# A change to a kernel

A Trainium2 kernel in raw Bass. Each change is traced through the code before it is run; then its result is given, and at the end why.

## The inputs

From the reference program:

~~~python
kernel_name = 'mk_prb_d1_jaxref_r8_7908f4'
~~~

The reference program's inputs, by name, type and shape:

~~~text
L0_attn_x: float32 [16, 512, 128]
L0_attn_Wqkv: float32 [384, 128]
L0_attn_Wout: float32 [128, 128]
L0_ffn_Wq: float32 [128, 128]
L0_ffn_Wk_c: float32 [128, 32]
L0_ffn_Wv_c: float32 [128, 32]
L0_ffn_Wk: float32 [32, 128]
L0_ffn_Wv: float32 [32, 128]
L0_ffn_Wo: float32 [128, 128]
L0_ffn_W_shared_in: float32 [128, 512]
L0_ffn_W_shared_out: float32 [256, 128]
L0_ffn_W1_shared: float32 [128, 512]
L0_ffn_W2_experts: float32 [8, 256, 128]
L0_ffn_Wg_gate: float32 [128, 2]
L0_ffn_We_gate: float32 [128, 8]
L0_ffn_group_bias: float32 [2]
L0_ffn_expert_bias: float32 [8]
L0_ffn_norm1_w: float32 [128]
L0_ffn_norm2_w: float32 [128]
~~~

## The kernel

This version passes the check below. Parts that the changes do not touch are left out, as marked.

~~~python
from contextlib import ExitStack
import numpy as np
import concourse.bass as bass
from concourse import mybir
ALU = mybir.AluOpType
ACT = mybir.ActivationFunctionType
AX = mybir.AxisListType
F32 = mybir.dt.float32
BF16 = mybir.dt.bfloat16
B, S, D = 16, 512, 128
H, DH = 16, 8
NT = S // 128
E, G, EPG = 8, 2, 4
NL = G + E
TERMS = 6
HROWS = TERMS * DH
MROWS = 3
HALF = 64
QK_PARTS = HALF + HROWS + MROWS
Q_PART = [0, 1, 0, 1, 2, 0]
K_PART = [0, 0, 1, 1, 0, 2]
VALUE_AT = 3
UNIT = H * NT
SHIFT_FREED = ((-2, -1, 0), (-1, 0, -2))
SCALE = float(1.0 / np.sqrt(DH))
FLOOR = float(np.exp(np.float32(-50.0)))
CEILING = float(np.exp(np.float32(50.0)))
EPS_DEN, EPS_LN, EPS_RMS = 1e-6, 1e-5, 1e-6
PLAIN, ROPE = 0, 1
QK_DMAS = TERMS * 4
VW = 48
DEN = 8 * S // 128
EVEN = [("v0", [1]), ("x1T", [3]), ("max_rope1", [5]), ("v1", [8]), ("gates", [11]), ("up0", [13]), ("down0", [18]),
        ("up1", [21]), ("down1", [26]), ("up2", [28]), ("down2", [33]), ("up3", [36]), ("down3", [41]),
        ("shared_out", [45]), ("max_plain0", [49]), ("y_plain", [53])]
ODD = [("xnT", [0]), ("q_plain", [4]), ("k_plain", [9]), ("max_plain1", [11]), ("exp0", [14]), ("exp1", [17]),
       ("exp2", [21]), ("exp3", [25]), ("exp4", [29]), ("exp5", [33]), ("exp6", [37]), ("y_rope", [40]),
       ("exp7", [46]), ("max_rope0", [50]), ("q_rope", [53]), ("k_rope", [57])]
TABLE = {"even": EVEN, "odd": ODD}
LAG = {"x1T": -2, "gates": -2, "max_rope1": -1, "y_plain": -1, "max_plain0": 0, "shared_out": -2, "v0": 0, "v1": 0,
       "xnT": 1, "q_plain": 1, "max_plain1": 0, "k_plain": 1, "y_rope": -1, "max_rope0": 0, "q_rope": 1, "k_rope": 1}
O_LAG = {"o_plain1": -1, "o_rope0": -1, "o_rope1": -1, "o_plain0": 0}
LAG |= {f"exp{n}": -2 for n in range(8)}
LAG |= {f"{w}{n}": -2 for n in range(4) for w in ("up", "down")}
AT = {"merge": 40, "invert": 28, "hi0": 8, "hi1": 11, "mid0": 11, "mid1": 24, "copy1": 18, "copy0": 52, "z": 26,
      "shares": 34, "top": 27, "square_x1": 45, "scale_x1": 53, "square_out": 5, "scale_out": 16, "stats": 36,
      "moments": 49, "act_x1T": 0, "act_max_rope1": 0, "act_up": 0, "act_max_plain0": 1, "act_v": 0,
      "act_max_plain1": 0, "act_xnT": 1, "act_q_plain": 1, "act_q_plain_2": 4, "act_k_plain": 0,
      "act_k_plain_2": 2, "dve_exp": 0, "act_max_rope0": 0, "dve_gates": 0, "dve_up": 2, "dve_down": 1,
      "dve_y_plain": 1, "dve_shared_out": 0, "dve_q_plain": 2, "dve_k_plain": 1, "dve_y_rope": 3, "dve_job": 1}
ORDER = [name for name, _ in EVEN + ODD]
LAST_BANKS = {"up0": 1, "down0": 2, "up1": 3, "down1": 4, "up2": 5, "down2": 6, "up3": 7, "shared_out": 1}
FIRST_LOOP, LAST_LOOP = 3, B - 2
def live(b, lag):
    return not isinstance(b, int) or 0 <= b + lag < B
def side_bank(b, job):
    if job[:3] == "exp" and b == B:
        return 1 + int(job[3:]) % 3
    if b == B + 1 and job[:3] == "exp":
        return 2 + int(job[3:]) % 6
    if b == B + 1 and job in LAST_BANKS:
        return LAST_BANKS[job]
    return 0
def uses_of_banks():
    used, seen = [0] * 8, {}
    for b in range(-1, B + 3):
        for job in ORDER:
            if live(b, LAG[job]):
                bank = side_bank(b, job)
                seen[b, job] = used[bank]
                used[bank] += 1
    return seen
SIDE_USES = uses_of_banks()
def side_uses(b, job):
    return SIDE_USES[b, job]
def cnt(b, lag, per, k):
    return b * per + (lag * per + k)
def need(eng, semaphore, value):
    if not isinstance(value, int) or value > 0:
        eng.wait_ge(semaphore, value)
def after(step, job, quarters=1):
    return dict(TABLE[step])[job][-1] + quarters
def score_bank(a, t):
    return (t + a) % 3
def shift_bank(a, t):
    return (t + 1 - a) % 3
def score_half(i):
    return i // 4 % 2
def shift_half(i):
    return 1 - i // 4 % 2
def jobs_at(step, t):
    return [name for name, at in TABLE[step] if t in at]
def layer_kernel(nc, x, wq, wkcT, wk, wvcT, wvp, wvr, wo, w_up, w_out, w2, w_gate, bias, norms, consts, out):
    ctx = ExitStack()
    with ctx:
        def sb(name, shape, dt=F32):
            return ctx.enter_context(nc.sbuf_tensor(name, shape, dt))
        def sem(name):
            return ctx.enter_context(nc.semaphore(name))
        score_ps = ctx.enter_context(nc.psum_tensor("score_ps", [128, 3, 512], F32))
        shift_ps = ctx.enter_context(nc.psum_tensor("shift_ps", [128, 3, 512], F32))
        o_ps = ctx.enter_context(nc.psum_tensor("o_ps", [128, 512], F32))
        side_ps = ctx.enter_context(nc.psum_tensor("side_ps", [128, 1, 512], F32))
        wq_raw = sb("wq_raw", [128, 3, 128])
        wq_sb = sb("wq_sb", [128, 3, 128])
        wkr_sb = sb("wkr_sb", [128, 128])
        wv_sb = sb("wv_sb", [128, 2, 128])
        wo_sb = sb("wo_sb", [128, 2, 128])
        w_up_sb = sb("w_up_sb", [128, 8, 128])
        w_out_sb = sb("w_out_sb", [128, 2, 128])
        w2_sb = sb("w2_sb", [128, 2, E * 128])
        w_gate_sb = sb("w_gate_sb", [128, NL])
        bias_sb = sb("bias_sb", [128, NL])
        norm_sb = sb("norm_sb", [128, 2, 128])
        const_sb = sb("const_sb", [128, 128 + 2 * S])
        ident = const_sb[:, 0:128]
        cos = const_sb[:, 128:128 + S]
        sin = const_sb[:, 128 + S:128 + 2 * S]
        ident_bf = sb("ident_bf", [128, 128], BF16)
        minus_half = sb("minus_half", [128, NT])
        rank0 = sb("rank0", [128, NT, EPG])
        qt = [sb(f"qt{a}", [QK_PARTS, H // 2, S], BF16) for a in range(2)]
        kt = [sb(f"kt{a}", [QK_PARTS, H // 2, S], BF16) for a in range(2)]
        vt = [sb(f"vt{a}", [128, NT, H // 2, VW]) for a in range(2)]
        v_stage = sb("v_stage", [128, NT, 2, 128])
        q_parts = [sb(f"q_parts{a}", [128, 3, S], BF16) for a in range(2)]
        k_parts = [sb(f"k_parts{a}", [128, 3, S], BF16) for a in range(2)]
        q_rest = sb("q_rest", [128, S])
        k_rest = sb("k_rest", [128, S])
        roped = sb("roped", [128, 2, S])
        turned = sb("turned", [128, 2, S])
        swung = sb("swung", [128, 2, S])
        weights = sb("weights", [128, 8, NT, S])
        factors = weights[0:32, 0, :, :].rearrange("p t n -> p (t n)")
        wkcT_sb, wvcT_sb, wvr_sb = (factors[:, 128 * n:128 * n + 128] for n in range(3))
        wk_sb = factors[:, 384:512]
        ones_f32 = weights[0:MROWS, 1, :, :].rearrange("p t n -> p (t n)")
        ones_row = ones_f32.bitcast(BF16).rearrange("p (h n) -> p h n", h=H // 2)
        negmax = sb("negmax", [128, 2, NT, 8])
        max_rest = sb("max_rest", [128, NT, 8])
        max_parts = sb("max_parts", [128, 2, NT, 24], BF16)
        max_rows = sb("max_rows", [24, 2, S], BF16)
        o_sb = sb("o_sb", [128, S])
        den = sb("den", [128, 2, DEN])
        inv_den = sb("inv_den", [128, 2, DEN])
        o_rows = nc.dram_tensor("o_rows", (128, S), F32, kind="Internal").ap()
        inv_rows = nc.dram_tensor("inv_rows", (H, S), F32, kind="Internal").ap()
        inv_wide = sb("inv_wide", [128, S])
        heads_raw = sb("heads_raw", [128, S])
        headsT = sb("headsT", [128, S])
        x_in = sb("x_in", [128, NT, 128])
        stats = sb("stats", [128, NT, 6])
        moments = sb("moments", [128, NT, 2])
        ln_var = sb("ln_var", [128, NT])
        ln_rstd = sb("ln_rstd", [128, NT])
        xn_new = sb("xn_new", [128, NT, 128])
        xn_mid = sb("xn_mid", [128, NT, 128])
        xn_old = sb("xn_old", [128, NT, 128])
        xnT = sb("xnT", [128, S])
        res_new = sb("res_new", [128, NT, 128])
        res_old = sb("res_old", [128, NT, 128])
        x1 = sb("x1", [128, NT, 128])
        out_sb = sb("out_sb", [128, NT, 128])
        sums = sb("sums", [128, 2, NT])
        rms = sb("rms", [128, 2, NT])
        x1T = sb("x1T", [128, S])
        tanh = sb("tanh", [128, S])
        square = tanh[:, :].rearrange("p (t c) -> p t c", t=NT)
        others = sb("others", [128, NT, 128])
        hidden = sb("hidden", [128, 4, S])
        logits = sb("logits", [128, NT, NL])
        in_group = sb("in_group", [128, 2, NT, 1])
        gap = sb("gap", [128, NT, 1])
        low = sb("low", [128, NT, 1])
        sel0 = sb("sel0", [128, NT, EPG])
        sel1 = sb("sel1", [128, NT, EPG])
        top = sb("top", [128, NT, 1])
        z = sb("z", [128, NT, 1 + EPG])
        ez = sb("ez", [128, NT, 1 + EPG])
        total = sb("total", [128, NT, 2])
        share = sb("share", [128, NT, 2])
        prob = sb("prob", [128, NT, EPG])
        above = [sb(f"above{s}", [128, NT, EPG - s]) for s in range(1, EPG)]
        rank = sb("rank", [128, NT, EPG])
        gate = sb("gate", [128, NT, E])
        loaded_first = sem("loaded_first")
        loaded = sem("loaded")
        ones_made = sem("ones_made")
        wq_made = sem("wq_made")
        kt_ones = sem("kt_ones")
        ready = sem("ready")
        passed = sem("passed")
        product = sem("product")
        merged = sem("merged")
        x_landed = sem("x_landed")
        stats_done = sem("stats_done")
        moments_done = sem("moments_done")
        var_done = sem("var_done")
        rstd_done = sem("rstd_done")
        xn_done = sem("xn_done")
        mid_landed = sem("mid_landed")
        old_landed = sem("old_landed")
        hi_done = [sem("hi_plain"), sem("hi_rope")]
        mid_done = [sem("mid_plain"), sem("mid_rope")]
        lo_done = [sem("lo_plain"), sem("lo_rope")]
        rope_done = sem("rope_done")
        rope_rest = sem("rope_rest")
        v_placed = [sem("v_plain"), sem("v_rope")]
        qk_landed = [[sem(f"qk{a}{g}") for g in range(2)] for a in range(2)]
        scored = sem("scored")
        max_taken = sem("max_taken")
        max_hi = sem("max_hi")
        max_r = sem("max_r")
        max_mid = sem("max_mid")
        max_split = sem("max_split")
        max_landed = [sem("max_plain"), sem("max_rope")]
        shifted = sem("shifted")
# ... lines 218 to 250 left out
        def table_rows(col, d0):
            by_d = consts[0:DH * 4, col:col + S].rearrange("(dd d0 g) n -> dd d0 g n", d0=2, g=4)
            return by_d[:, d0, 0, :].unsqueeze(1).broadcast_to([DH // 2, 16, S])
        def partners_apart(w, d0):
            return w.rearrange("p (c dd d0 g) -> p d0 dd g c", c=4, dd=DH // 2, d0=2)[:, d0]
        def half_of(w, d0):
            return w[:, 64 * d0:64 * d0 + 64].rearrange("p (dd g c) -> p dd g c", dd=DH // 2, g=4)
        FIRST_LOADS = ((const_sb[:, 0:128], consts[:, 0:128]), (wq_raw[:], wq[:, 0:3, :]))
        LOADS = ((wkcT_sb, wkcT), (wk_sb, wk[:, 0, :]), (wvcT_sb, wvcT), (wvr_sb, wvr), *((dst[64 * d0:64 * d0 + 64, :], table_rows(col, d0 ^ partner))
# ... lines 260 to 263 left out
        READY = 1 + EPG + 2
        ONES = 16 * 4
        ROUTE_A, ROUTE_B = 9, 19
        QK_ALL = 16 * QK_DMAS
        def stand(eng):
            eng.sem_inc(passed, 1)
        def full(eng, b, job):
            eng.wait_ge(side_full[side_bank(b, job)], side_uses(b, job) + 1)
        def free(b, job):
            return side_free[side_bank(b, job)]
        def taken(eng, b, job):
            if live(b, LAG[job]):
                eng.wait_ge(side_free[side_bank(b, job)], side_uses(b, job) + 1)
        def bank(b, job):
            at = side_bank(b, job)
            if at == 0:
                return side_ps[:, 0, :]
            if at < 4:
                return score_ps[:, at - 1, :]
            return shift_ps[:, at - 4, :] if at < 7 else o_ps[:, :]
        def tiles(ap):
            return ap.rearrange("p (t c) -> p t c", t=NT)
        def norms_done(b, lag, which):
            if isinstance(b, int):
                n = sum(live(c, -3) + live(c, -1) for c in range(-1, b))
                return n + (live(b, -3) if which == 0 else 0)
            head = sum(live(c, -3) + live(c, -1) for c in range(-1, FIRST_LOOP))
            return (b + (-FIRST_LOOP)) * 2 + (head + (1 if which == 0 else 0))
        def all_steps(eng, even, odd, after_first=None):
            for b in range(-1, B + 3):
                even(b)
                odd(b)
                if b == -1 and after_first:
                    after_first()
        def place_term(eng, a, gh, t, ab, is_q):
            row, c = HALF * ab + 8 * t, 2 * gh + ab
            to, parts, part = (qt, q_parts, Q_PART) if is_q else (kt, k_parts, K_PART)
            eng.dma_start(to[a][row:row + 8, 4 * gh:4 * gh + 4, :],
                          parts[a][c:128:4, part[t], :]).then_inc(qk_landed[a][gh], 16)
# ... lines 303 to 315 left out
            def hold(semaphore, value):
                if not isinstance(value, int) or value > 0:
                    sp.wait_ge(semaphore, value)
                    stand(sp)
            def place_qk(b, lag, a, gh):
                if not live(b, lag):
                    return
                for s in (hi_done[a], mid_done[a], lo_done[a]):
                    hold(s, cnt(b, lag, 2, 2))
                if not isinstance(b, int) or b + lag > 0:
                    hold(shifted, cnt(b, lag - 1, 2 * UNIT, UNIT * a + UNIT // 2 * (gh + 1)))
                for t in range(TERMS):
                    for ab in range(2):
                        place_term(sp, a, gh, t, ab, True)
                        if not (b + lag == 0 and a == PLAIN):
                            place_term(sp, a, gh, t, ab, False)
            def place_max(b, job):
                lag, a, gh = LAG[job], int(job[4:-1] == "rope"), int(job[-1])
                if live(b, lag):
                    taken(sp, b, job)
                    stand(sp)
                    for ab in range(2):
                        row = HALF * ab + HROWS
                        sp.dma_start(qt[a][row:row + MROWS, 4 * gh:4 * gh + 4, :],
                                     max_rows[12 * ab:12 * ab + 12, gh, :]).then_inc(max_landed[a], 16)
# ... lines 341 to 348 left out
                    sp.dma_start(o_rows, o_sb[:]).then_inc(o_out, 16)
                    hold(o_out, cnt(b, lag, 64, 16 * (2 * a + gh + 1)))
                    by_head = o_rows.rearrange("(r c) n -> r c n", c=16)
                    sp.dma_start(den[:, gh, :], by_head[:, DH, :].rearrange("r (p n) -> r p n", n=DEN)).then_inc(den_moved, 16)
                    sp.dma_start(heads_raw[64 * gh:64 * gh + 64, :], by_head[:, 0:DH, :]).then_inc(rows_moved, 16)
            def widen(b, a):
                if live(b, -1):
                    hold(inv_done, cnt(b, -1, 2, a + 1))
                    hold(inv_back, cnt(b, -1, 32, 16 * a))
                    sp.dma_start(inv_rows.rearrange("(g h) (p n) -> (h p) g n", g=2, n=DEN), inv_den[:])\
                        .then_inc(inv_out, 16)
                    hold(inv_out, cnt(b, -1, 32, 16 * (a + 1)))
                    hold(normed, cnt(b, -1, 2, a))
                    sp.dma_start(inv_wide[:], inv_rows.unsqueeze(1).broadcast_to([H, DH, S]))\
                        .then_inc(inv_back, 16)
            def swing(b, n):
                if live(b, 1):
                    taken(sp, b, ("q_rope", "k_rope")[n])
                    stand(sp)
                    hold(rope_done, cnt(b, 1, 2, 0))
                    for d0 in range(2):
                        sp.dma_start(swung[64 * d0:64 * d0 + 64, n, :],
                                     turned[64 * (1 - d0):64 * (1 - d0) + 64, n, :]).then_inc(swung_landed[n], 16)
            def even(b):
                place_qk(b, 0, PLAIN, 1)
                place_max(b, "max_rope1")
                if live(b, -1):
                    taken(sp, b + (-1), "y_rope")
                    stand(sp)
                    hold(mid_landed, cnt(b, -1, 16, 16))
                    sp.dma_start(xn_old[:], xn_mid[:]).then_inc(old_landed, 16)
                move_o(b, "o_plain1")
                if live(b, 0):
                    hold(old_landed, cnt(b, -1, 16, 16))
                    hold(xn_done, cnt(b, 0, NT, NT))
                    sp.dma_start(xn_mid[:], xn_new[:]).then_inc(mid_landed, 16)
                if live(b, 1) and live(b, 0):
                    hold(xn_done, cnt(b, 1, NT, 0))
                    sp.dma_start(x_in[:], x[b + 1]).then_inc(x_landed, 16)
                widen(b, PLAIN)
                if live(b, -3):
                    hold(final_done, cnt(b, -3, 1, 1))
                    sp.dma_start(out[b + (-3)], out_sb[:]).then_inc(stored, 16)
                if live(b, -2):
                    hold(final_done, cnt(b, -2, 1, 0))
                    taken(sp, b + (-1), "y_plain")
                    stand(sp)
                    sp.dma_start(res_old[:], res_new[:]).then_inc(res_moved, 16)
                if live(b, -1):
                    hold(res_moved, cnt(b, -1, 16, 0))
                    sp.dma_start(res_new[:], x[b + (-1)]).then_inc(res_landed, 16)
                place_qk(b, 0, ROPE, 0)
                place_max(b, "max_plain0")
                move_o(b, "o_rope0")
            def odd(b):
                place_qk(b, 0, ROPE, 1)
                place_max(b, "max_plain1")
                move_o(b, "o_rope1")
                widen(b, ROPE)
                place_qk(b, 1, PLAIN, 0)
                place_max(b, "max_rope0")
                move_o(b, "o_plain0")
                swing(b, 0)
                swing(b, 1)
            all_steps(sp, even, odd)
            sp.wait_ge(stored, 16 * B)
        @block.tensor
        def _(pe):
            pe.wait_ge(loaded_first, 16 * len(FIRST_LOADS))
            def merge_weights():
                pe.wait_ge(loaded, 16 * len(LOADS))
                to = o_ps[:, :]
                pe.matmul(to[:, 0:128], wkcT_sb[:, :], wk_sb[:, :], start=True, stop=True)
                pe.matmul(to[:, 128:256], wvcT_sb[:, :], wvr_sb[:, :], start=True, stop=True).then_inc(product, 1)
                pe.wait_ge(merged, 4)
            def score(b, a, t):
                if not live(b, 0):
                    return
                i, tile = t // 4, t % 4
                if i % 8 == 0 and tile == 0:
                    pe.wait_ge(qk_landed[a][i // 8], cnt(b, 0, QK_ALL, QK_ALL))
                last = (-1, 0, -2)[t] if a == PLAIN and t < 3 else t - 2
                need(pe, max_taken, cnt(b, 0, 2 * UNIT, UNIT * a + last))
                row, slot = HALF * score_half(i), 4 * (i // 8) + i % 4
                pe.matmul(score_ps[:, score_bank(a, t), :],
                          qt[a][row:row + HROWS, slot, 128 * tile:128 * tile + 128],
                          kt[a][row:row + HROWS, slot, :], start=True, stop=True).then_inc(scored, 1)
            def shift(b, lag, a, t):
                if not live(b, lag):
                    return
                i, tile = t // 4, t % 4
                if isinstance(b, int) and b == 0 and a == PLAIN and t == 0:
                    pe.wait_ge(kt_ones, ONES)
                if i % 8 == 0 and tile == 0:
                    pe.wait_ge(max_landed[a], cnt(b, lag, 64, 32 * (i // 8 + 1)))
                need(pe, weighed, cnt(b, lag, 2 * UNIT, UNIT * a + SHIFT_FREED[a][t] if t < 3 else UNIT * a + t - 2))
                row, slot = HALF * shift_half(i), 4 * (i // 8) + i % 4
                pe.matmul(shift_ps[:, shift_bank(a, t), :],
                          kt[a][row:row + HROWS + MROWS, slot, 128 * tile:128 * tile + 128],
                          qt[a][row:row + HROWS + MROWS, slot, :], start=True, stop=True).then_inc(shifted, 1)
            def value(b, lag, a, quad, tile):
                if not live(b, lag):
                    return
                if tile == 0:
                    if a == PLAIN:
                        pe.wait_ge(clip_pool, cnt(b, lag, 16, 4 * quad + 4))
                    else:
                        pe.wait_ge(weighed, cnt(b, lag, 2 * UNIT, UNIT + 16 * (quad + 1)))
                    if quad == 0:
                        pe.wait_ge(v_placed[a], cnt(b, lag, 2, 4))
                    if quad % 2 == 0:
                        need(pe, o_copied, cnt(b, lag, 4, 2 * a + quad // 2))
                ab = shift_half(4 * quad)
                for j in range(4):
                    mm = pe.matmul(o_ps[32 * j:32 * j + 32, :],
                                   vt[a][:, tile, 4 * (quad // 2) + j, 16 * ab:16 * ab + 32],
                                   weights[:, 4 * (quad % 2) + j, tile, :],
                                   start=(quad % 2 == 0 and tile == 0), stop=(quad % 2 == 1 and tile == 3))
                mm.then_inc(valued, 1)
            def side(b, job):
                lag = LAG[job]
                if not live(b, lag):
                    return
                to, at = bank(b, job), side_bank(b, job)
                if at and side_uses(b, job) == 0:
                    if at < 4:
                        pe.wait_ge(max_taken, 2 * UNIT * B)
                    elif at < 7:
                        pe.wait_ge(weighed, 2 * UNIT * B)
                    else:
                        pe.wait_ge(o_copied, 4 * B)
                need(pe, side_free[at], side_uses(b, job))
                def turn(src, n=128):
                    for tile in range(NT):
                        mm = pe.transpose(to[0:n, 128 * tile:128 * tile + 128], src(tile), ident)
                    mm.then_inc(side_full[at], 1)
                if job[:4] == "max_":
                    a, gh = int(job[4:-1] == "rope"), int(job[-1])
                    pe.wait_ge(max_split, cnt(b, lag, 4, 2 * a + gh + 1))
                    for tile in range(NT):
                        mm = pe.transpose(to.bitcast(BF16)[0:24, 128 * tile:128 * tile + 128],
                                          max_parts[:, gh, tile, :], ident_bf[:, :])
                    mm.then_inc(side_full[at], 1)
                elif job[:2] == "y_":
                    a = int(job == "y_rope")
                    pe.wait_ge(normed, cnt(b, lag, 2, a + 1))
                    for tile in range(NT):
                        mm = pe.matmul(to[:, 128 * tile:128 * tile + 128], headsT[:, 128 * tile:128 * tile + 128],
                                       wo_sb[:, a, :], start=True, stop=True)
                    mm.then_inc(side_full[at], 1)
                elif job == "xnT":
                    pe.wait_ge(xn_done, cnt(b, lag, NT, NT))
                    turn(lambda tile: xn_new[:, tile, :])
                elif job in ("q_plain", "k_plain", "q_rope", "k_rope"):
                    if job[1:] == "_plain":
                        taken(pe, b, "xnT")
                    if isinstance(b, int) and b == -1 and job == "q_plain":
                        pe.wait_ge(wq_made, 6)
                    w = {"q_plain": wq_sb[:, 0, :], "k_plain": wq_sb[:, 1, :], "q_rope": wq_sb[:, 2, :], "k_rope": wkr_sb[:, :]}[job]
                    pe.matmul(to, w, xnT[:, :], start=True, stop=True).then_inc(side_full[at], 1)
                elif job in ("v0", "v1"):
                    for j in range(2):
                        tile = 2 * int(job[1]) + j
                        mm = pe.matmul(to[:, 256 * j:256 * j + 256], xnT[:, 128 * tile:128 * tile + 128],
                                       wv_sb[:, :, :].rearrange("p a c -> p (a c)"), start=True, stop=True)
                    mm.then_inc(side_full[at], 1)
                elif job == "x1T":
                    pe.wait_ge(x1_done, cnt(b, lag, 1, 1))
                    turn(lambda tile: x1[:, tile, :])
                elif job == "gates":
                    taken(pe, b, "x1T")
                    for tile in range(NT):
                        mm = pe.matmul(to[:, NL * tile:NL * tile + NL], x1T[:, 128 * tile:128 * tile + 128],
                                       w_gate_sb[:, :], start=True, stop=True)
                    mm.then_inc(side_full[at], 1)
                elif job[:2] == "up" or job[:4] == "down":
                    w = 2 * int(job[-1]) + int(job[0] == "d")
                    pe.matmul(to, w_up_sb[:, w, :], x1T[:, :], start=True, stop=True).then_inc(side_full[at], 1)
                elif job == "shared_out":
                    taken(pe, b, "down3")
                    for tile in range(NT):
                        for c in range(2):
                            mm = pe.matmul(to[:, 128 * tile:128 * tile + 128],
                                           hidden[:, c, 128 * tile:128 * tile + 128], w_out_sb[:, c, :],
                                           start=(c == 0), stop=(c == 1))
                    mm.then_inc(side_full[at], 1)
                else:
                    n = int(job[3:])
                    tile, e = n // 2, n % 2
                    for c in range(2):
                        mm = pe.matmul(to, hidden[:, 2 + c, 128 * tile:128 * tile + 128],
                                       w2_sb[:, c, 512 * e:512 * e + 512], start=(c == 0), stop=(c == 1))
                    mm.then_inc(side_full[at], 1)
            def step(b, which):
                for t in range(UNIT):
                    i = t // 4
                    unit, k = divmod(i + 11, 16)
                    if which == "even":
                        score(b, PLAIN, t)
                        shift(b, -1, ROPE, t)
                        if t % 4 == VALUE_AT:
                            value(b, -1, (PLAIN, ROPE)[unit], k // 4, k % 4)
                    else:
                        if t == AT["merge"] and isinstance(b, int) and b == -1:
                            merge_weights()
                        score(b, ROPE, t)
                        shift(b, 0, PLAIN, t)
                        if t % 4 == VALUE_AT:
                            value(b, unit - 1, (ROPE, PLAIN)[unit], k // 4, k % 4)
                    for job in jobs_at(which, t):
                        side(b, job)
            all_steps(pe, lambda b: step(b, "even"), lambda b: step(b, "odd"))
        @block.scalar
        def _(act):
            def weigh(b, lag, a, t):
                if not live(b, lag):
                    return
                i, tile = t // 4, t % 4
                if i % 4 == 0:
                    need(act, valued, cnt(b, lag, 32, 16 * a + 4 * (i // 4) - 7 + tile))
                act.wait_ge(shifted, cnt(b, lag, 2 * UNIT, UNIT * a + t + 1))
                act.activation(weights[:, i % 8, tile, :], shift_ps[:, shift_bank(a, t), :], ACT.Exp,
                               scale=SCALE).then_inc(weighed, 1)
            def copy_max(b, job):
                lag, a, gh = LAG[job], int(job[4:-1] == "rope"), int(job[-1])
                if live(b, lag):
                    full(act, b, job)
                    need(act, max_landed[1 - a], cnt(b, lag + a - 1, 64, 32 * (gh + 1)))
                    act.activation(max_rows[:, gh, :], bank(b, job).bitcast(BF16)[0:24, 0:S],
                                   ACT.Copy).then_inc(free(b, job), 1)
            def copy_o(b, job):
                lag, a, gh = O_LAG[job], int(job[2:-1] == "rope"), int(job[-1])
                if live(b, lag):
                    act.wait_ge(valued, cnt(b, lag, 32, 16 * a + 8 * (gh + 1)))
                    need(act, o_out, cnt(b, lag, 64, 16 * (2 * a + gh)))
                    act.activation(o_sb[:, :], o_ps[:, :], ACT.Copy).then_inc(o_copied, 1)
            def copy_side(b, job, dst):
                if live(b, LAG[job]):
                    full(act, b, job)
                    act.activation(dst, bank(b, job), ACT.Copy).then_inc(free(b, job), 1)
            def scale(b, dst, which, lag):
                if live(b, lag) and b + lag < B - 1:
                    act.wait_ge(rms_done, norms_done(b, lag, which) + 1)
                    for tile in range(NT):
                        scaling = act.activation(dst[:, tile, :], dst[:, tile, :], ACT.Copy,
                                                 scale=rms[:, which, tile:tile + 1])
                    scaling.then_inc(rms_used[which], 1)
            def part(b, lag, t, job, quarter, a, src, parts, hi):
                if t == quarter and live(b, lag):
                    which = int(job[0] == "k")
                    if hi and a == PLAIN:
                        full(act, b, job)
                    elif hi:
                        act.wait_ge(rope_done, cnt(b, lag, 2, 1 + which))
                    if hi:
                        for gh in range(2):
                            need(act, qk_landed[a][gh], cnt(b, lag, QK_ALL, 0))
                        act.activation(parts[a][:, 0, :], src, ACT.Copy).then_inc(hi_done[a], 1)
                    else:
                        if a == PLAIN:
                            taken(act, b, job)
                        else:
                            act.wait_ge(rope_rest, cnt(b, lag, 2, 1 + which))
                        act.activation(parts[a][:, 1, :], src, ACT.Copy).then_inc(mid_done[a], 1)
            def even(b):
                for t in range(UNIT):
                    weigh(b, -1, ROPE, t)
                    if t == AT["scale_out"]:
                        scale(b, out_sb, 1, -3)
                    if t == after("even", "x1T", AT["act_x1T"]):
                        copy_side(b, "x1T", x1T[:, :])
                    if t == after("even", "max_rope1", AT["act_max_rope1"]):
                        copy_max(b, "max_rope1")
                    part(b, 0, t, "q_rope", AT["hi0"], ROPE, roped[:, 0, :], q_parts, True)
                    part(b, 0, t, "k_rope", AT["hi1"], ROPE, roped[:, 1, :], k_parts, True)
                    for n in range(4):
                        if t == after("even", f"up{n}", AT["act_up"]) and live(b, -2):
                            full(act, b, f"up{n}")
                            if n:
                                taken(act, b, f"up{n - 1}")
                            else:
                                need(act, summed, norms_done(b, -1, 0))
                            act.activation(tanh[:, :], bank(b, f"up{n}"), ACT.Tanh, scale=0.5).then_inc(tanh_done, 1)
                    if t == AT["copy1"]:
                        copy_o(b, "o_plain1")
                    part(b, 0, t, "q_rope", AT["mid0"], ROPE, q_rest[:, :], q_parts, False)
                    part(b, 0, t, "k_rope", AT["mid1"], ROPE, k_rest[:, :], k_parts, False)
                    if t == after("even", "max_plain0", AT["act_max_plain0"]):
                        copy_max(b, "max_plain0")
                    if t == AT["z"] and live(b, -2):
                        act.wait_ge(route, cnt(b, -2, ROUTE_A + ROUTE_B, ROUTE_A))
                        act.activation(ez[:], z[:], ACT.Exp).then_inc(z_exp, 1)
                    if t == AT["copy0"]:
                        copy_o(b, "o_rope0")
                    for n in range(2):
                        if t == after("even", f"v{n}", AT["act_v"]) and live(b, 0):
                            for a in range(2):
                                need(act, v_placed[a], cnt(b, 0, 2, 2))
                            copy_side(b, f"v{n}", v_stage[:, 2 * n:2 * n + 2, :, :].rearrange("p t a c -> p (t a c)"))
            def odd(b):
                for t in range(UNIT):
                    weigh(b, 0, PLAIN, t)
                    if t == AT["scale_x1"]:
                        scale(b, x1, 0, -1)
                    if t == after("odd", "max_plain1", AT["act_max_plain1"]):
                        copy_max(b, "max_plain1")
                    if t == after("odd", "xnT", AT["act_xnT"]):
                        copy_side(b, "xnT", xnT[:, :])
                    part(b, 1, t, "q_plain", after("odd", "q_plain", AT["act_q_plain"]), PLAIN, bank(b, "q_plain"), q_parts, True)
                    part(b, 1, t, "q_plain", after("odd", "q_plain", AT["act_q_plain_2"]), PLAIN, q_rest[:, :], q_parts, False)
                    part(b, 1, t, "k_plain", after("odd", "k_plain", AT["act_k_plain"]), PLAIN, bank(b, "k_plain"), k_parts, True)
                    part(b, 1, t, "k_plain", after("odd", "k_plain", AT["act_k_plain_2"]), PLAIN, k_rest[:, :], k_parts, False)
                    if t == AT["copy1"]:
                        copy_o(b, "o_rope1")
                    if t == after("odd", "max_rope0", AT["act_max_rope0"]):
                        copy_max(b, "max_rope0")
                    if t == AT["copy0"]:
                        copy_o(b, "o_plain0")
                    if t == UNIT - 1 and b == -1:
                        for gh in range(2):
                            for term in range(TERMS):
                                if gh == 0 and term in (0, 2, 5):
                                    act.wait_ge((hi_done, mid_done, lo_done)[K_PART[term]][PLAIN], 2)
                                for ab in range(2):
                                    place_term(act, PLAIN, gh, term, ab, False)
            act.wait_ge(loaded_first, 16 * len(FIRST_LOADS))
            for n in range(3):
                for d0 in range(2):
                    act.activation(half_of(wq_sb[:, n, :], d0), partners_apart(wq_raw[:, n, :], d0),
                                   ACT.Copy).then_inc(wq_made, 1)
            all_steps(act, even, odd)
        @block.vector
        def _(dve):
            pair = float(np.array([0x3F803F80], np.uint32).view(np.float32)[0])
            dve.memset(ones_f32, pair).then_inc(ones_made, 1)
            def constants():
                dve.wait_ge(loaded, 16 * len(LOADS))
                dve.tensor_copy(ident_bf[:, :], ident).then_inc(merged, 1)
                dve.wait_ge(product, 1)
                for d0 in range(2):
                    dve.tensor_copy(half_of(wkr_sb[:, :], d0), partners_apart(o_ps[:, 0:128], d0)).then_inc(merged, 1)
                dve.tensor_copy(wv_sb[:, 1, :], o_ps[:, 128:256]).then_inc(merged, 1)
            def maximum(b, a, t):
                if not live(b, 0):
                    return
                i, tile = t // 4, t % 4
                if t % 32 == 0:
                    need(dve, max_split, cnt(b, 0, 4, 2 * a + i // 8 - 1))
                dve.wait_ge(scored, cnt(b, 0, 2 * UNIT, UNIT * a + t + 1))
                dve.tensor_reduce(negmax[:, i // 8, tile, i % 8:i % 8 + 1], score_ps[:, score_bank(a, t), :], AX.X, ALU.max,
                                  negate=True).then_inc(max_taken, 1)
            def invert(b, a):
                if live(b, -1):
                    dve.wait_ge(den_moved, cnt(b, -1, 64, 32 * (a + 1)))
                    need(dve, inv_out, cnt(b, -1, 32, 16 * a))
                    if a == PLAIN:
                        dve.tensor_scalar(den[:], den[:], EPS_DEN, None, ALU.add).then_inc(den_done, 1)
                        dve.wait_ge(den_done, cnt(b, -1, 1, 1))
                    dve.reciprocal(inv_den[:], den[:]).then_inc(inv_done, 1)
            def add_side(b, job, dst, other):
                full(dve, b, job)
                dve.tensor_tensor(dst, tiles(bank(b, job)), other, ALU.add).then_inc(free(b, job), 1)
            def mix(b, n, half):
                if not live(b, -2):
                    return
                tile, e = n // 2, 2 * half
                if half == 0:
                    full(dve, b, f"exp{n}")
                    if n == 0:
                        dve.wait_ge(route, cnt(b, -2, ROUTE_A + ROUTE_B, ROUTE_A + ROUTE_B))
                        need(dve, joined, cnt(b, -2, 1, 0))
                        taken(dve, b, "shared_out")
                    else:
                        taken(dve, b, f"exp{n - 1}")
                else:
                    dve.wait_ge(mixed, cnt(b, -2, 8, n + 1))
                def product(k):
                    return bank(b, f"exp{n}")[:, 128 * (e + k):128 * (e + k) + 128]
                def share_of(k):
                    return gate[:, tile, 4 * (n % 2) + e + k:4 * (n % 2) + e + k + 1]
                dve.scalar_tensor_tensor(out=out_sb[:, tile, :], in0=product(0), scalar=share_of(0),
                                         in1=out_sb[:, tile, :], op0=ALU.mult, op1=ALU.add)
                if n % 2 == 0 and half == 0:
                    last = dve.tensor_scalar(others[:, tile, :], product(1), share_of(1), None, ALU.mult)
                else:
                    last = dve.scalar_tensor_tensor(out=others[:, tile, :], in0=product(1), scalar=share_of(1),
                                                    in1=others[:, tile, :], op0=ALU.mult, op1=ALU.add)
                last.then_inc(mixed if half == 0 else free(b, f"exp{n}"), 1)
            def last_norm(dst, which, signal, value):
                dve.wait_ge(rms_done, 2 * B - 2 + 2 * which)
                for tile in range(NT):
                    scaling = dve.scalar_tensor_tensor(out=dst[:, tile, :], in0=dst[:, tile, :],
                                                       scalar=rms[:, which, tile:tile + 1], in1=norm_sb[:, which, :],
                                                       op0=ALU.mult, op1=ALU.mult)
                scaling.then_inc(signal, 1)
                if which == 1:
                    dve.wait_ge(signal, value)
                    dve.wait_ge(res_moved, 16 * B)
                    dve.tensor_tensor(dst[:], dst[:], res_old[:], ALU.add).then_inc(final_done, 1)
            def mean_square(b, which, lag):
                dve.wait_ge(squared, norms_done(b, lag, which) + 1)
                dve.tensor_reduce(sums[:, which, :], square, AX.X, ALU.add).then_inc(summed, 1)
            def even(b):
                for t in range(UNIT):
# ... lines 753 to 788 left out
                    if t == after("even", "shared_out", AT["dve_shared_out"]) and live(b, -2):
                        need(dve, stored, cnt(b, -2, 16, 0))
                        add_side(b, "shared_out", out_sb[:], x1[:])
                    for tile in range(NT if live(b, 1) else 0):
                        if t == AT["stats"] + 2 * tile:
                            if tile == 0:
# ... lines 795 to 802 left out
            def odd(b):
                for t in range(UNIT):
# ... lines 805 to 807 left out
                    for job, rest, quarter in (("q_plain", q_rest, after("odd", "q_plain", AT["dve_q_plain"])), ("k_plain", k_rest, after("odd", "k_plain", AT["dve_k_plain"]))):
                        if t == quarter and live(b, 1):
                            dve.wait_ge(hi_done[PLAIN], cnt(b, 1, 2, 1 + int(job[0] == "k")))
                            need(dve, mid_done[ROPE], cnt(b, 1, 2, 0))
                            need(dve, lo_done[ROPE], cnt(b, 1, 2, 0))
                            parts = q_parts if job[0] == "q" else k_parts
                            dve.tensor_tensor(rest[:, :], bank(b, job), parts[PLAIN][:, 0, :],
                                              ALU.subtract).then_inc(free(b, job), 1)
# ... lines 816 to 838 left out
        def _(pool):
            pool.memset(minus_half[:, :], -0.5).then_inc(ready, 1)
            pool.wait_ge(ready, 1)
            def constants():
                for e in range(EPG):
                    pool.memset(rank0[:, :, e:e + 1], float(EPG - 1 - e)).then_inc(ready, 1)
                for a in range(2):
                    pool.memset(vt[a][:], 0.0).then_inc(ready, 1)
                pool.wait_ge(ready, READY)
                for a in range(2):
                    for ab in range(2):
                        pool.memset(vt[a][:, :, :, 32 * ab + DH:32 * ab + DH + 1], 1.0).then_inc(v_placed[a], 1)
# ... lines 851 to 855 left out
                def part(k):
                    return max_parts[:, gh].rearrange("p t (ab k g) -> p t ab k g", ab=2, k=3)[:, :, :, k, :]
                def heads_of(ap):
                    return ap.rearrange("p t (ab g) -> p t ab g", ab=2)
# ... lines 860 to 870 left out
            def place_v(b, a):
                if not live(b, 0):
                    return
                taken(pool, b, "v1")
                need(pool, valued, cnt(b, -1, 32, 16 * (a + 1)))
                stand(pool)
                for ab in range(2):
                    src = v_stage[:, :, a, :].rearrange("p t (h ab c) -> p t h ab c", ab=2, c=DH)[:, :, :, ab, :]
                    pool.tensor_copy(vt[a][:, :, :, 32 * ab:32 * ab + DH], src).then_inc(v_placed[a], 1)
            def root(b, lag, which):
                if not live(b, lag):
                    return
                pool.wait_ge(summed, norms_done(b, lag, which) + 1)
                stand(pool)
                pool.tensor_scalar(sums[:, which, :], sums[:, which, :], 1.0 / D, EPS_RMS, ALU.mult,
                                   ALU.add).then_inc(mean_done, 1)
                pool.wait_ge(mean_done, norms_done(b, lag, which) + 1)
                pool.tensor_tensor(rms[:, which, :], sums[:, which, :], minus_half[:, :], ALU.pow).then_inc(rms_done, 1)
            def norm_weight(b, dst, which, lag, signal):
                if live(b, lag) and b + lag < B - 1:
                    pool.wait_ge(rms_used[which], cnt(b, lag, 1, 1))
                    pool.tensor_tensor(dst[:], dst[:], norm_sb[:, which, :].unsqueeze(1).broadcast_to([128, NT, 128]),
                                       ALU.mult).then_inc(signal, 1)
            def clip(b, i):
                if live(b, 0):
                    pool.wait_ge(weighed, cnt(b, 0, 2 * UNIT, NT * (i + 1)))
                    stand(pool)
                    pool.tensor_scalar(weights[:, i % 8], weights[:, i % 8], CEILING, FLOOR, ALU.min,
                                       ALU.max).then_inc(clip_pool, 1)
            def router(b, first):
                if not live(b, -2):
                    return
                k = [0 if first else ROUTE_A]
                base = lambda n: cnt(b, -2, ROUTE_A + ROUTE_B, n)
                def then(ins):
                    k[0] += 1
                    ins.then_inc(route, 1)
                    pool.wait_ge(route, base(k[0]))
                    stand(pool)
                def wide(ap, n):
                    return ap.broadcast_to([128, NT, n])
# ... lines 912 to 932 left out
                for s in range(1, EPG):
                    c, n = above[s - 1], EPG - s
                    then(tt(c[:], prob[:, :, 0:n], prob[:, :, s:EPG], ALU.subtract))
                    then(pool.tensor_scalar(c[:], c[:], 0.0, None, ALU.is_ge))
                    then(tt(rank[:, :, s:EPG], (rank0 if s == 1 else rank)[:, :, s:EPG], c[:], ALU.add))
                    if s == 1:
                        then(tt(rank[:, :, 0:1], rank0[:, :, 0:1], c[:, :, 0:1], ALU.subtract))
                        then(tt(rank[:, :, 1:n], rank[:, :, 1:n], c[:, :, 1:n], ALU.subtract))
                    else:
                        then(tt(rank[:, :, 0:n], rank[:, :, 0:n], c[:], ALU.subtract))
                then(pool.tensor_scalar(rank[:], rank[:], 1.5, None, ALU.is_lt))
# ... lines 944 to 947 left out
            def join(b):
                if live(b, -3):
                    taken(pool, b + (-1), "exp7")
                    pool.tensor_tensor(out_sb[:], out_sb[:], others[:], ALU.add).then_inc(joined, 1)
                    pool.wait_ge(joined, cnt(b, -3, 1, 1))
            def turn(b, n):
                if live(b, 0):
                    pool.wait_ge(swung_landed[n], cnt(b, 0, 32, 32))
                    stand(pool)
                    pool.tensor_tensor(roped[:, n, :], roped[:, n, :], swung[:, n, :], ALU.add).then_inc(rope_done, 1)
            def divide(b, a):
                if live(b, -1):
                    pool.wait_ge(inv_back, cnt(b, -1, 32, 16 * (a + 1)))
                    pool.wait_ge(rows_moved, cnt(b, -1, 64, 32 * (a + 1)))
                    y = (b + (-1), "y_rope") if a == PLAIN else (b, "y_plain")
                    if live(y[0], LAG[y[1]]):
                        full(pool, *y)
                    pool.tensor_tensor(headsT[:, :], heads_raw[:, :], inv_wide[:, :], ALU.mult).then_inc(normed, 1)
            def rope_less_first(b, n, rest, parts):
                if live(b, 0):
                    pool.wait_ge(hi_done[ROPE], cnt(b, 0, 2, n + 1))
                    pool.wait_ge(mid_done[PLAIN], cnt(b, 0, 2, 2))
                    pool.tensor_tensor(rest[:, :], roped[:, n, :], parts[ROPE][:, 0, :],
                                       ALU.subtract).then_inc(rope_rest, 1)
            def third(b, lag, a, n, rest, parts):
                if live(b, lag):
                    pool.wait_ge(mid_done[a], cnt(b, lag, 2, n + 1))
                    pool.tensor_tensor(parts[a][:, 2, :], rest[:, :], parts[a][:, 1, :],
                                       ALU.subtract).then_inc(lo_done[a], 1)
            def square_out(b):
                if live(b, -3):
                    join(b)
                    pool.tensor_tensor(square, out_sb[:], out_sb[:], ALU.mult).then_inc(squared, 1)
            def finish(b):
                if live(b, -3) and b - 3 < B - 1:
                    norm_weight(b, out_sb, 1, -3, scaled)
                    pool.wait_ge(scaled, cnt(b, -3, 1, 1))
                    pool.wait_ge(res_moved, cnt(b, -3, 16, 16))
                    pool.tensor_tensor(out_sb[:], out_sb[:], res_old[:], ALU.add).then_inc(final_done, 1)
            def square_x1(b):
                if live(b, -1):
                    taken(pool, b, "y_rope")
                    pool.tensor_tensor(square, x1[:], x1[:], ALU.mult).then_inc(squared, 1)
# ... lines 991 to 1047 left out
def kernel(**inputs):
# ... lines 1049 to 1051 left out
    def in_order(w):
        return w.reshape(-1, 2, 4, 2, DH).transpose(0, 1, 3, 4, 2).reshape(-1, 128)
    def swapped(w):
        return w.reshape(-1, 64, 2)[:, :, ::-1].reshape(-1, 128)
# ... lines 1056 to 1082 left out
    for name, a in arrays.items():
        a = np.ascontiguousarray(a)
        feeds[f"in_{name}_dram"] = a
        aps[name] = nc.dram_tensor(f"in_{name}_dram", a.shape, mybir.dt.from_np(a.dtype), kind="ExternalInput").ap()
    out = nc.dram_tensor("out_0_dram", (B, 128, NT, D), F32, kind="ExternalOutput").ap()
# ... lines 1088 to 1093 left out
~~~

## The check

Each version is built for the chip and then run in the instruction-level simulator with its race detector on. The run must end, and the outputs must be finite and agree with the reference within bounds. A version can fail by a data race, a semaphore race, a deadlock, NaN or inf, wrong values, a read of memory that it has not written, or a refusal by the build. The simulator fills memory that was never written with NaN and refuses most reads of bytes that still belong to an earlier tile. The race detector takes semaphore waits and drains, with what follows from them, as order. Queue order serves between TensorE's matmuls and transposes, except in the row-tile case below; on another engine it does not order a compute instruction's write after an earlier compute instruction's read, whatever the distance. It also counts as data races, when nothing orders them, two engines on one PSUM bank and 32-partition quadrant, reads included; two matmuls from different row tiles of one tiling mode into one bank and quadrant; and two Pool instructions in which different Q7 cores both read or both write the same 16 partitions, the cores being counted from each operand's start partition. A wait on an engine's compute instruction covers its earlier compute instructions. Most reads of SBUF or PSUM bytes last written under another tensor's name are refused, padding included.

## Change 1, to the kernel above

~~~diff
--- before.py
+++ after.py
@@ -19,7 +19,7 @@
 QK_PARTS = HALF + HROWS + MROWS
 Q_PART = [0, 1, 0, 1, 2, 0]
 K_PART = [0, 0, 1, 1, 0, 2]
-VALUE_AT = 3
+VALUE_AT = 7
 UNIT = H * NT
 SHIFT_FREED = ((-2, -1, 0), (-1, 0, -2))
 SCALE = float(1.0 / np.sqrt(DH))
@@ -541,19 +541,18 @@
                     mm.then_inc(side_full[at], 1)
             def step(b, which):
                 for t in range(UNIT):
-                    i = t // 4
-                    unit, k = divmod(i + 11, 16)
+                    twos = [divmod(t // 4 + n, 16) for n in (10, 11)]
                     if which == "even":
                         score(b, PLAIN, t)
                         shift(b, -1, ROPE, t)
-                        if t % 4 == VALUE_AT:
+                        for unit, k in twos if t % 8 == VALUE_AT else ():
                             value(b, -1, (PLAIN, ROPE)[unit], k // 4, k % 4)
                     else:
                         if t == AT["merge"] and isinstance(b, int) and b == -1:
                             merge_weights()
                         score(b, ROPE, t)
                         shift(b, 0, PLAIN, t)
-                        if t % 4 == VALUE_AT:
+                        for unit, k in twos if t % 8 == VALUE_AT else ():
                             value(b, unit - 1, (ROPE, PLAIN)[unit], k // 4, k % 4)
                     for job in jobs_at(which, t):
                         side(b, job)
~~~

### Trace

1. The diff, hunk by hunk.
   - Hunk 1: `VALUE_AT` goes from 3 to 7. It is used only as the slot test in `step`.
   - Hunk 2, first lines: `unit, k = divmod(i + 11, 16)` becomes a list `twos` with offsets 10 and 11.
   - Hunk 2, even and odd branches: `value` is called twice when `t % 8 == 7` instead of once when `t % 4 == 3`. Touched: the issue position of matmuls into `o_ps`, reads of `weights` and `vt`, increments of `valued`, and waits on `clip_pool`, `weighed`, `v_placed`, `o_copied`. No shape, buffer or semaphore is new.

2. Are the same values issued, in the same order? Old: i = t//4 runs 0..15, giving i+11 = 11..26, which is unit 0 with k 11..15, then unit 1 with k 0..10. New: t = 7, 15, ..., 63 gives t//4 = 1, 3, ..., 15, and the pairs (11,12), (13,14), (15,16), ..., (25,26). The set and order match. The removed `i` has no other use in the printed `step`; `score` and `shift` have their own. What changes is time: the value of an even i moves from t = 4i+3 to t = 4i+7, and the odd ones stay.

3. Operands and accumulation: `start=(quad % 2 == 0 and tile == 0)` and `stop` depend on quad and tile, and both are unchanged. The pair (15,16) at t = 23 crosses units: k = 15 of unit 0, then k = 0 of unit 1. That second call waits `o_copied` for count 2*a + quad//2, so Scalar must have copied the finished half. In odd, `copy_o(b, "o_plain0")` is at `AT["copy0"]` = 52 and `copy_o(b, "o_rope1")` at `AT["copy1"]` = 18. For b = 0 in odd, unit 0 is not live, as lag is -1. PLAIN quad 0 then needs `o_copied` ≥ 0, which `need` skips.

4. Does the delay starve a consumer of `valued`? Scalar's `weigh` has `need(act, valued, cnt(b, lag, 32, 16 * a + 4 * (i // 4) - 7 + tile))` for i % 4 == 0. This guards the overwrite of `weights[:, i % 8, tile, :]`. In turn the PE's `shift` has `need(pe, weighed, ... UNIT * a + t - 2)` for t ≥ 3, so the PE stands at shift t until weigh t-3 is done. The delayed value must thus be issued before shift t+3 for a weigh at t.

5. First trips, odd(0), a = PLAIN, b = 0. Quad 0 of weigh (t = 0..3) wants -7+tile, below zero: skipped. Quad 1 (t = 16..19) wants -3..0: skipped. Quad 2 (t = 32..35) wants 1, 2, 3, 4.

6. Issue slots in odd(0). Unit 1 is lag 0, PLAIN. t = 23: k = 0 (k = 15 is not live). t = 31: t//4 = 7, 17 and 18, so k = 1, 2. t = 39: t//4 = 9, 19 and 20, so k = 3, 4. In the earlier code k = 3 stood at i = 8, t = 35.
   Weighs 32, 33 and 34 need `valued` 1, 2, 3; these come from k = 0, 1, 2, all issued by t = 31. Weigh 35 needs 4, which is the increment of k = 3.

7. Who is waiting when? At t = 38 the PE reaches shift(38), needing `weighed` ≥ 36, i.e. weighs 0..35 finished. Weigh 35 waits for `valued` ≥ 4. The fourth increment, `mm.then_inc(valued, 1)`, is in value k = 3, which sits on the PE queue at t = 39, behind shift(38). Can the PE pass that wait? The Trainium skill's TensorE page says matmuls stay in program order, with only LDWEIGHTS pulled ahead, so value k = 3 cannot start first. Scalar's later work is likewise behind its own `weigh`. The cycle is closed: PE on `weighed`, Scalar on `valued`.

8. Does the earlier slot show the contrast? k = 3 at t = 35 precedes shift(38), by three slots; the four-slot delay spends more than that slack. The same shape recurs in even: weigh ROPE t = 3 wants 32b+12, k = 11 of PLAIN now at t = 7, while shift(6) wants weigh 3.

9. Anything failing earlier? At b = -1, `live` turns off every `value` in both branches, so `merge_weights` into `o_ps` at t = 40 sees no change. In even(0) lag -1 is not live. Value k = 0 waits `clip_pool` 4, which rests on `weighed` 16, met long before t = 23. Value k = 4 at t = 39 is never reached. The unseen lines of `even`, `odd` and `router` cannot add to `valued` on behalf of a queued matmul in any printed wait.

10. Forecast: the stall at odd(0), t = 38 is certain on any timing, since both waits count fixed increments. No data race or wrong value is met before it. The run should stop with the PE and Scalar waiting on each other.

Verdict before the run: it deadlocks (chance of passing: 2 in 100).

### Result

The version deadlocked.

~~~text
DeadlockException: Deadlock detected!
simulate(): machine quiescent with 54 timeline(s) still parked — deadlock:
  core 0 I-16656: parked on SemWait { wait: SyncWait { sync_type: semaphore, id: 142, ant_name: Some("valued"), wait_mode: sem_ge_imm, wait_value: Some(4), wait_reg: None }, receive_overhead_ns: 4 }
  core 0 I-22720: parked on SemWait { wait: SyncWait { sync_type: semaphore, id: 131, ant_name: Some("scored"), wait_mode: sem_ge_imm, wait_value: Some(104), wait_reg: None }, receive_overhead_ns: 7 }
  core 0 I-227: parked on SemWait { wait: SyncWait { sync_type: semaphore, id: 181, ant_name: Some("side_free0"), wait_mode: sem_ge_imm, wait_value: Some(13), wait_reg: None }, receive_overhead_ns: 0 }
[cut]
~~~

## Trying a fix

Step 7 found it: `valued` 4 is Scalar's weigh 35. `scored` 104 = 64 + 39 + 1 is Vector's maximum(39), so score(39) never ran and shift(38) holds the PE. The cut message ties `side_free0` 13 to no cause. `VALUE_AT = 7` is at fault; the pairs may stay.

~~~diff
--- before.py
+++ after.py
@@ -20,5 +20,5 @@
 Q_PART = [0, 1, 0, 1, 2, 0]
 K_PART = [0, 0, 1, 1, 0, 2]
-VALUE_AT = 7
+VALUE_AT = 5
 UNIT = H * NT
 SHIFT_FREED = ((-2, -1, 0), (-1, 0, -2))
~~~

k = 3 now issues at t = 37, after shift(37), which needs only `weighed` 35, and before shift(38). The same margin serves weighs 3, 19 and 51. `copy_o` at 18 and 52 gets its last value at 21 and 53, whose shifts need counts 19 and 51. The later value of each pair comes two slots earlier than in the kernel, so a left-out Pool placement of `clip` or `place_v` could still stall the PE. No wait count changes. Chance of passing: 89 in 100.

The patched version passed the check.

The pass bears out the forecast's margins: the stall is gone, and the left-out Pool code did not stall the PE at these slots. The patched version was not run on a chip. It cures the fault. Both `value` calls stay paired and no wait is added. Each pair's later value gives up two slots of distance from its producers, the earlier one is two slots late. A slot of 6 would put k = 3 behind `shift` of t = 38.

## Why change 1 failed

An in-order queue must not hold an increment behind a wait that rests on that increment. The order comes from the code's waits, with the Trainium skill's TensorE page for matmuls in program order and its statement that ScalarE's queue is strict FIFO. Before the change, k = 3 at t = 35 protected these lines. A chip would hang likewise (not run).

The trace in hindsight. The forecast was right, and by the right cause: steps 5 to 7 decided it and hold when recounted.

Step 8 is false in "weigh ROPE t = 3 wants 32b+12": with lag -1 the count is 32b - 32 + 12 = 32b - 20. The shape it draws in even still stands, since k = 11 at t = 7 follows shift 6; the patched version issues that k = 11 at t = 5, ahead of shift 6.

The message fits step 9's finding that nothing fails earlier and step 10's forecast that the run stops here.

To carry over. When matmuls on an in-order queue are moved later in their loop, find the increment each one gives, the consumer waiting for it, and whether an instruction now ahead of it on the same queue waits on that consumer.
